# Stage-1 activation transposes for row tiles 4 to 15 moved from TensorE and PSUM to DMA transposes on the sync queue

A Trainium2 kernel in raw Bass, reviewed for correctness before it was run.

## The reference

~~~python
import numpy as np
import jax
import jax.numpy as jnp
def _softmax(x, axis=-1):
    return jax.nn.softmax(x, axis=axis)
def _gelu(x):
    return jax.nn.gelu(x, approximate=True)
def _silu(x):
    return jax.nn.silu(x)
def _sigmoid(x):
    return jax.nn.sigmoid(x)
def _layernorm(x, axis=-1, eps=1e-05):
    m = jnp.mean(x, axis=axis, keepdims=True)
    v = jnp.var(x, axis=axis, keepdims=True)
    return (x - m) / jnp.sqrt(v + eps)
def _scatter_add(tgt, idx, src, axis=0):
    return tgt.at[idx].add(src)
def _segment_sum(src, seg, n):
    return jax.ops.segment_sum(src, seg, n)
kernel_name = 'mk_flamingo_gated_d1_seqx_r2_b094e6'
def setup_inputs(seed: int=0):
    np.random.seed(seed)
    _w = jnp.asarray
    def _rec_inputs():
        import jax
        import jax.numpy as jnp
        _rk = jax.random.key(seed)
        x = -0.000125 + 0.9999 * jax.random.normal(jax.random.fold_in(_rk, 1), (2, 1024, 2048), jnp.float32)
        _lenS = 1024 - jax.random.randint(jax.random.fold_in(_rk, 7), (2,), 0, max(1, 1024 // 4) + 1, jnp.int32)
        _lenS2 = 2048 - jax.random.randint(jax.random.fold_in(_rk, 8), (2,), 0, max(1, 2048 // 4) + 1, jnp.int32)
        _ctx_4096P = jax.random.normal(jax.random.fold_in(_rk, 11), (2, 16, 2048), jnp.float32)
        _ctx_4096c = jax.random.dirichlet(jax.random.fold_in(_rk, 511), 0.3 * jnp.ones((16,), jnp.float32), (2, 2048))
        _ctx_4096t = jnp.einsum('bsk,bkd->bsd', _ctx_4096c, _ctx_4096P)
        _ctx_4096t = _ctx_4096t * jax.lax.rsqrt(jnp.mean(jnp.square(_ctx_4096t)) + 1e-12) * 0.953939
        ctx_4096 = -5.72187e-05 + 0.999849 * (_ctx_4096t + 0.3 * jax.random.normal(jax.random.fold_in(_rk, 611), (2, 2048, 2048), jnp.float32))
        _g = jax.random.normal(jax.random.fold_in(_rk, 9001), (2, 1), jnp.float32)
        _g = jnp.sign(_g) * jnp.maximum(jnp.abs(_g), 1.0) + (_g == 0) * 1.0
        g_xattn = _g[0]
        g_ffn = _g[1]
        return (x, ctx_4096, g_xattn, g_ffn)
    x, ctx_4096, g_xattn, g_ffn = _rec_inputs()
    def _L0_xattn_setup():
        import jax, jax.numpy as jnp
        import numpy as np
        QMIN = 0.0
        QMAX = 255.0
        def fake_quant(x, scale, zp):
            s = scale.reshape(())
            z = zp.reshape(())
            q = jnp.clip(jnp.round(x / s + z), QMIN, QMAX)
            return (q - z) * s
        key = jax.random.key(seed)
        k1, k2 = jax.random.split(key)
        B, M, K, N = (4, 1024, 2048, 2048)
        x1 = jax.random.normal(k1, (B, M, K), dtype=jnp.float32)
        x2 = jax.random.normal(k2, (B, K, N), dtype=jnp.float32)
        x1_scale = jnp.full((1,), 8.0 / 255.0, dtype=jnp.float32)
        x1_zp = jnp.full((1,), 128.0, dtype=jnp.float32)
        x2_scale = jnp.full((1,), 8.0 / 255.0, dtype=jnp.float32)
        x2_zp = jnp.full((1,), 128.0, dtype=jnp.float32)
        return {'x1': x1, 'x2': x2, 'x1_scale': x1_scale, 'x1_zp': x1_zp, 'x2_scale': x2_scale, 'x2_zp': x2_zp}
    _L0_xattn_all = _L0_xattn_setup()
    _L0_xattn_in = {k: v for k, v in _L0_xattn_all.items() if k in ('x1_scale', 'x1_zp', 'x2_scale', 'x2_zp')}
    del _L0_xattn_all
    def _L0_ffn_setup():
        import jax, jax.numpy as jnp
        import numpy as np
        NUM_EXPERTS = 4
        HIDDEN = 2048
        RANK = 8
        ALPHA = 8.0
        SCALE = ALPHA / RANK
        key = jax.random.key(seed)
        ks = jax.random.split(key, 6)
        B, T, H, E, R = (4, 2048, HIDDEN, NUM_EXPERTS, RANK)
        x = jax.random.normal(ks[0], (B, T, H), dtype=jnp.float32)
        W_up = jax.random.normal(ks[1], (H, H), dtype=jnp.float32) / np.sqrt(H)
        gate_w = jax.random.normal(ks[2], (E, H), dtype=jnp.float32) / np.sqrt(H)
        expert_bias = jnp.zeros((E,), dtype=jnp.float32)
        lora_A = jax.random.normal(ks[3], (E, R, H), dtype=jnp.float32) / np.sqrt(H)
        lora_B = jax.random.normal(ks[4], (E, H, R), dtype=jnp.float32) * 0.01
        return {'x': x, 'W_up': W_up, 'gate_w': gate_w, 'expert_bias': expert_bias, 'lora_A': lora_A, 'lora_B': lora_B}
    _L0_ffn_all = _L0_ffn_setup()
    _L0_ffn_in = {k: v for k, v in _L0_ffn_all.items() if k in ('W_up', 'gate_w', 'expert_bias', 'lora_A', 'lora_B')}
    del _L0_ffn_all
    return {'x': x, 'ctx_4096': ctx_4096, 'g_xattn': g_xattn, 'g_ffn': g_ffn, 'L0_xattn_x1_scale': _L0_xattn_in['x1_scale'], 'L0_xattn_x1_zp': _L0_xattn_in['x1_zp'], 'L0_xattn_x2_scale': _L0_xattn_in['x2_scale'], 'L0_xattn_x2_zp': _L0_xattn_in['x2_zp'], 'L0_ffn_W_up': _L0_ffn_in['W_up'], 'L0_ffn_gate_w': _L0_ffn_in['gate_w'], 'L0_ffn_expert_bias': _L0_ffn_in['expert_bias'], 'L0_ffn_lora_A': _L0_ffn_in['lora_A'], 'L0_ffn_lora_B': _L0_ffn_in['lora_B']}
def reference(x, ctx_4096, g_xattn, g_ffn, L0_xattn_x1_scale, L0_xattn_x1_zp, L0_xattn_x2_scale, L0_xattn_x2_zp, L0_ffn_W_up, L0_ffn_gate_w, L0_ffn_expert_bias, L0_ffn_lora_A, L0_ffn_lora_B):
    import jax
    import jax.numpy as jnp
    def _L0_xattn_ref(x1, x2, x1_scale, x1_zp, x2_scale, x2_zp):
        import jax, jax.numpy as jnp
        import numpy as np
        QMIN = 0.0
        QMAX = 255.0
        def fake_quant(x, scale, zp):
            s = scale.reshape(())
            z = zp.reshape(())
            q = jnp.clip(jnp.round(x / s + z), QMIN, QMAX)
            return (q - z) * s
        q1 = fake_quant(x1, x1_scale, x1_zp)
        q2 = fake_quant(x2, x2_scale, x2_zp)
        return jnp.matmul(q1, q2)
    def _L0_ffn_ref(x, W_up, gate_w, expert_bias, lora_A, lora_B):
        import jax, jax.numpy as jnp
        import numpy as np
        NUM_EXPERTS = 4
        HIDDEN = 2048
        RANK = 8
        ALPHA = 8.0
        SCALE = ALPHA / RANK
        B, T, H = x.shape
        E = gate_w.shape[0]
        x_flat = x.reshape(-1, H)
        logits = x_flat @ gate_w.T + expert_bias
        top1 = jnp.argmax(logits, axis=-1)
        one_hot = jax.nn.one_hot(top1, E, dtype=x_flat.dtype)
        base_out = jnp.einsum('bth,oh->bto', x, W_up)
        z = jnp.einsum('nh,erh->ner', x_flat, lora_A)
        d = jnp.einsum('ner,ehr->neh', z, lora_B) * SCALE
        delta = jnp.einsum('neh,ne->nh', d, one_hot)
        return base_out + delta.reshape(B, T, H)
    x = x + jnp.tanh(g_xattn[0]) * _L0_xattn_ref(_layernorm(x, axis=-1), ctx_4096, L0_xattn_x1_scale, L0_xattn_x1_zp, L0_xattn_x2_scale, L0_xattn_x2_zp)
    x = x + jnp.tanh(g_ffn[0]) * _L0_ffn_ref(_layernorm(x, axis=-1), L0_ffn_W_up, L0_ffn_gate_w, L0_ffn_expert_bias, L0_ffn_lora_A, L0_ffn_lora_B)
    return x
_drawn_inputs = setup_inputs
def setup_inputs(seed=0):
    import zlib
    import numpy as np
    out = dict(_drawn_inputs(seed))
    spreads = {'L0_ffn_expert_bias': (0.0, 0.8)}
    factors = {'L0_ffn_gate_w': 8.0, 'L0_ffn_lora_A': 8.0, 'L0_ffn_lora_B': 8.0}
    for name, (base, spread) in spreads.items():
        noise = np.random.default_rng([zlib.crc32(name.encode()), seed]).standard_normal(out[name].shape)
        drawn = base * np.exp(spread * noise) if base else spread * noise
        out[name] = jnp.asarray(drawn.astype(out[name].dtype))
    for name, factor in factors.items():
        out[name] = (out[name] * factor).astype(out[name].dtype)
    return out
~~~

## The kernel before

This version passed the check below.

Parts that the change does not touch are left out, as marked.

~~~python
import concourse.bass as bass
from concourse import mybir
from contextlib import ExitStack
F32, BF16, F16, I32, I16 = (mybir.dt.float32, mybir.dt.bfloat16, mybir.dt.float16, mybir.dt.int32,
                            mybir.dt.int16)
F32R = mybir.dt.float32r
ALU = mybir.AluOpType
ACT = mybir.ActivationFunctionType
AX = mybir.AxisListType
P = 128
MAGIC = float(2 ** 23)
EPS = 1e-5
HIGH = -4096
LINKS = 9
def build(nc, x, ctx, w, b_t, scal, out):
    ROWS, D = x.shape
    TILES = ROWS // P
    KT = D // P
    PER = TILES // 2
    NB = 512
    NCH = D // NB
    KG = 4
    CT = ctx.shape[0]
    CB = CT // 2
    E, R = 4, 8
    EXT = E + E * R
    ZR = 3 * E * R
    WC = D + EXT
    CUT = [0, 416, 832, 1248, 1666, WC]
    GROUP = 8
    XB = 5
    HEAD = 4
    KEEP = 4
    BY_PE = 2
    HALF = KT // 2
    SPARE = 5
    YS = 2.0 ** 9
    WS = 2.0 ** 14
    UN = 1.0 / (YS * WS)
# ... lines 40 to 42 left out
    wrow_d = nc.dram_tensor("w_back_row", (KT, P), F32).ap()
    h_t = nc.dram_tensor("h_scratch", (TILES - KEEP, P, D), F32).ap()
    order = [(t, n) for n in range(NCH) for t in range(HEAD)] + [
        (t, n) for t in range(HEAD, TILES) for n in range(NCH)]
    place = {tn: g for g, tn in enumerate(order)}
    ROT = (0, 1, 2, 3, 4, 7)
    es = ExitStack()
    with es:
        def sb(name, shape, dt):
            return es.enter_context(nc.sbuf_tensor(name, shape, dt))
        def sem(name):
            return es.enter_context(nc.semaphore(name))
        ARENA = 2 * KT * WC
        SHIFT = ARENA - CT * D
        arena = sb("arena", [P, ARENA], F16)
        X = sb("rows", [P, XB, D], F32)
        T = sb("normed", [P, WC], F32)
        HL = sb("halves", [P, 2, D], F16)
        YT = sb("rows_T", [P, 2, 2, KT, P], F16)
        S0 = sb("stage0", [P, WC], F32)
        with nc.sbuf_tensor("stage1", [P, WC], F32) as S1:
# ... lines 64 to 66 left out
        WR = S0[:, 0:D]
        arena_bf = arena[:, :].bitcast(BF16)
        arena_i16 = arena[:, :].bitcast(I16)
        q1T = YT[:, :, :, :, :].rearrange("p a h k m -> p (a h k m)").bitcast(BF16).rearrange(
            "p (b k m) -> p b k m", b=4, k=KT)
        def q1(t):
            return HL[:, t % 2, :].bitcast(BF16)
        def q1_i16(t):
            return HL[:, t % 2, :].bitcast(I16)
        def Q(b, n, kt):
            a = SHIFT + ((b * NCH + n) * KT + kt) * NB
            return arena_bf[:, a:a + NB]
        def Qc(c, integer=False):
            a = SHIFT + c * D
            return (arena_i16 if integer else arena_bf)[:, a:a + D]
        def early(i):
            a = SHIFT + CB * D + i * 2 * D
            return arena[:, a:a + 2 * D].bitcast(F32)
        def W(kt, half, a=0, b=WC):
            return arena[:, (2 * kt + half) * WC + a:(2 * kt + half) * WC + b]
        stage = [S0[:, 0:D], S1[:, 0:D], early(6), early(7)]
        def ctx_stage(c):
            if c < CB:
                return c % 8, early(c % 8), c - 8
            i = (c - CB) % 4 if c < CB + 12 else (c - CB) % 2
            return 8 + i, stage[i], {2: 14, 3: 15}.get(i) if c < CB + 4 else (c - 4 if c < CB + 14 else c - 2)
        loads_c = [[k for k in range(CT) if ctx_stage(k)[0] == i] for i in range(12)]
        wbuf = [T, S0, S1]
        W_LOADS = [(n, n % 3) for n in range(HALF)] + [
            (8, 2), (9, 0), (10, 1), (11, 2), (12, 0), (13, 1), (14, 2), (15, 1)] + [
            (8, 2), (9, 1), (10, 0), (11, 2), (12, 1), (13, 0), (14, 2), (15, 1)]
        def w_loaded(i):
            return 16 * sum(1 for n, k in W_LOADS[:i + 1] if k == W_LOADS[i][1])
        NS = 10
        sc = sb("scal", [P, NS], F32)
# ... lines 102 to 107 left out
        ln = sb("ln", [P, 2, 12], F32)
        rsum = sb("rsum", [P, 2], F32)
        wsum = sb("wsum", [P, KT], F32)
        wp = sb("wpow", [P, KT], F32)
        wa = sb("wscale", [P, KT], F32)
        wc = sb("wback", [P, KT], F32)
        rt = sb("route", [P, 3, E], F32)
        prio = sb("prio", [P, E], F32)
        rm = sb("route_max", [P, 2], F32)
        z0 = sb("z", [P, E * R], F32)
        zb = sb("z_stack", [P, 3, E * R], F32)
        zT = sb("z_stack_T", [ZR, P], F32)
        names = ("rs1 rs2 nrs1 c1 c2 m1 m2 dl1 dl2 tx tf coef cd ce pm PM rPM sc2 gs dh ct").split()
        V = {n: dv[:, i:i + 1] for i, n in enumerate(names)}
        s1, z1, s2, z2, gx, gf = (sc[:, i:i + 1] for i in range(6))
        bias_row = sc[:, 6:6 + E]
        def L(u, name):
            i = "mean var ve sd u au bu rstd nmr qn qs qb".split().index(name)
            return ln[:, u % 2, i:i + 1]
        bank = [es.enter_context(nc.psum_tensor(f"bank{i}", [P, NB], F32)) for i in range(8)]
        TR = [bank[5][:, :], bank[6][:, :]]
        ZP = bank[7][0:ZR, 0:P]
        s_scal = sem("scal_loaded"); s_braw = sem("b_loaded"); s_bhi = sem("b_high")
        s_bst = sem("b_stack_ready")
        s_x = [sem(f"row_tile_loaded{i}") for i in range(XB + 1)]
        s_st = [sem(f"row_tile_stored{i}") for i in range(XB + 1)]
        s_c = [sem(f"ctx_loaded{i}") for i in range(12)]
        s_w = [sem(f"w_loaded{i}") for i in range(3)]
        s_id = sem("constants_made"); s_idb = sem("ident_bf_made"); s_d1 = sem("delta1_parts_made"); s_dv = sem("derived_step"); s_tanh = sem("tanh_done")
        s_pool = sem("pool_step")
        s_bn = sem("bn_done"); s_ag = sem("aggr_done"); s_ve = sem("var_eps"); s_sd = sem("sd_done")
        s_nt = sem("newton_step"); s_sb = sem("quant_scale_ready"); s_norm = sem("normed")
        s_qi = sem("q1_rounded"); s_q1 = sem("q1_ready"); s_xp = sem("x_corrected"); s_rs = sem("row_term")
        s_tr = sem("transposed"); s_ev = sem("transposes_out")
        s_evb = sem("second_half_out")
        s_mm = sem("chunk_done"); s_epi = sem("chunk_out")
        s_cr = sem("ctx_rounded"); s_q2 = sem("ctx_ready")
        s_sum = sem("w_abs_sum"); s_wp = sem("w_pow"); s_wa = sem("w_scale"); s_hi = sem("w_high")
        s_lo = sem("w_ready")
        s_pm = sem("pow_max"); s_PM = sem("pow_max_all")
        s_yh = sem("y_high"); s_yl = sem("y_low"); s_yt = sem("yT_group"); s_ye = sem("yT_out")
        s_wc = sem("w_back_scale"); s_wr0 = sem("w_back_row_parked"); s_wr = sem("w_back_row_loaded")
        s_dt = sem("y_transposed_by_dma")
        s_m2 = sem("chunk2_done"); s_dl = sem("delta_done"); s_rt = sem("route_step"); s_zs = sem("z_stack_ready")
        s_zt = sem("z_transposed"); s_ze = sem("zT_ready"); s_e2 = sem("chunk2_out")
        block = es.enter_context(nc.Block())
        def turn(u):
            if u >= TILES:
                u -= KEEP
            return u if u < SPARE else u - 1
        def slot(u):
            return XB if u == SPARE else turn(u) % XB
        def nth(u):
            return 0 if u == SPARE else turn(u) // XB
        def Xc(u, a, b):
            return T[:, a:b] if u == SPARE else X[:, slot(u), a:b]
        def Xt(u):
            return Xc(u, 0, D)
        def loaded(u):
            return s_x[slot(u)], 16 * (nth(u) + 1)
        def stored(u):
            return s_st[slot(u)], 16 * (nth(u) + 1)
        def rows_of(s):
            return TILES - KEEP + s if s < KEEP else s - KEEP
        @block.sync
        def _(sp):
            def row(u):
                if nth(u) > 0:
                    sp.wait_ge(s_st[slot(u)], 16 * nth(u))
                if u >= TILES:
                    sp.wait_ge(*stored(u - TILES - KEEP))
                    src = h_t[u - TILES - KEEP]
                else:
                    src = x_t[u]
                sp.dma_start(Xt(u), src).then_inc(s_x[slot(u)], 16)
            def store(t):
                sp.wait_ge(s_epi, place[(t, NCH - 1)] + 1)
                sp.dma_start(h_t[t], Xt(t)).then_inc(s_st[slot(t)], 16)
            def ctx_tile(c):
                i, buf, frees = ctx_stage(c)
                if frees is not None and frees >= 0:
                    sp.wait_ge(s_cr, frees + 1)
                sp.dma_start(buf, ctx[c]).then_inc(s_c[i], 16)
            def load_w(i):
                n, k = W_LOADS[i]
                before = [j for j in range(i) if W_LOADS[j][1] == k]
                if not before:
                    if k:
                        sp.wait_ge(s_cr, CT)
                    else:
                        sp.wait_ge(*stored(SPARE))
                if before:
                    j = before[-1]
                    if HALF <= j < KT:
                        sp.wait_ge(s_sum, j + 1)
                    else:
                        sp.wait_ge(s_lo, j + 1 if j < HALF else j - HALF + 1)
                if i == KT + 2:
                    sp.wait_ge(s_yl, 1)
                sp.dma_start(wbuf[k][:, :], w_t[n]).then_inc(s_w[k], 16)
            sp.dma_start(sc[:, :], scal).then_inc(s_scal, 16)
            row(0)
            ctx_tile(0)
            row(1)
            for c in range(1, 4):
                ctx_tile(c)
            row(2)
            row(3)
            for c in range(4, 8):
                ctx_tile(c)
            row(4)
            for c in range(8, 10):
                ctx_tile(c)
            row(5)
            for c in (10, 11, 12, 13, 16, 17, 14, 15, 18, 19):
                ctx_tile(c)
            store(0)
            store(1)
            ctx_tile(20)
            ctx_tile(21)
            row(6)
            store(2)
            row(7)
            store(3)
            ctx_tile(22)
            row(8)
            ctx_tile(23)
            row(9)
            store(4)
            ctx_tile(24)
            ctx_tile(25)
            ctx_tile(26)
            row(10)
            store(5)
            ctx_tile(27)
            ctx_tile(28)
            ctx_tile(29)
            load_w(0)
            store(6)
            ctx_tile(30)
            ctx_tile(31)
            row(11)
            load_w(1)
            load_w(2)
            store(7)
            row(12)
            load_w(3)
            store(8)
            row(13)
            load_w(4)
            load_w(5)
            store(9)
            row(14)
            load_w(6)
            load_w(7)
            store(10)
            row(15)
            load_w(8)
            load_w(9)
            load_w(10)
            store(11)
            for i in range(11, KT + 2):
                load_w(i)
            row(TILES + KEEP)
            for i in range(KT + 2, KT + 8):
                load_w(i)
            sp.wait_ge(s_lo, 15)
            sp.dma_start(Braw, b_t).then_inc(s_braw, 16)
            sp.wait_ge(s_wc, 1)
            sp.dma_start(wrow_d.rearrange("k p -> p k"), wc[:, :],
                         allow_slow_non_contiguous=True).then_inc(s_wr0, 16)
            sp.wait_ge(s_wr0, 16)
            sp.wait_ge(s_lo, KT)
            sp.dma_start(WR, wrow_d.rearrange("k p -> (k p)").unsqueeze(0).to_broadcast([P, D])).then_inc(s_wr, 16)
            for s in range(BY_PE, TILES):
                if s + 3 < TILES:
                    row(TILES + s + 3)
                sp.wait_ge(s_yl, s + 1)
                sp.wait_ge(s_m2, 5 * (s - 1))
                sp.dma_start_transpose(YT[:, s % 2].rearrange("p h k m -> p (h k) m"),
                                       HL[:, :, :].rearrange("p h d -> p (h d)")).then_inc(s_dt, 16)
        @block.gpsimd
        def _(pool):
            for m in (idb, idh, idf):
                nc.gpsimd.memset(m[:, :], 0.0).then_inc(s_pool, 1)
            pool.wait_ge(s_pool, 3)
            nc.gpsimd.affine_select(out=idb[:, :], in_=idb[:, :], compare_op=ALU.not_equal, fill=1.0, base=0,
                                    pattern=[[-1, P]], channel_multiplier=1).then_inc(s_idb, 1)
            for m in (idh, idf):
                nc.gpsimd.affine_select(out=m[:, :], in_=m[:, :], compare_op=ALU.not_equal, fill=1.0, base=0,
                                        pattern=[[-1, P]], channel_multiplier=1).then_inc(s_id, 1)
            for e in range(E):
                nc.gpsimd.memset(prio[:, e:e + 1], float(E - e)).then_inc(s_id, 1)
            nc.gpsimd.memset(d1[:, :, :], 0.0).then_inc(s_id, 1)
            pool.wait_ge(s_pm, 1)
            nc.gpsimd.partition_all_reduce(V["PM"], V["pm"], P, bass.bass_isa.ReduceOp.max).then_inc(s_PM, 1)
        @block.scalar
        def _(act):
            A = nc.scalar.activation
            def sqrt(u):
                act.wait_ge(s_ve, u + 1)
                A(L(u, "sd"), L(u, "ve"), ACT.Sqrt).then_inc(s_sd, 1)
            def quant(t):
                act.wait_ge(s_sb, t + 1)
                if t >= 2:
                    act.wait_ge(s_tr, 2 * (t - 1))
                A(q1_i16(t), Xt(t), ACT.Relu, bias=L(t, "qb"), scale=L(t, "qs")).then_inc(s_qi, 1)
                with act.If_ne(flag2, 0):
                    act.wait_ge(s_q1, t + 1)
                    if t >= 1:
                        act.wait_ge(s_tr, 2 * t)
                    A(q1(t + 1), q1(t), ACT.Identity, accum_out=rsum[:, 0:1]).then_inc(s_rs, 1)
                    act.wait_ge(s_rs, 2 * t + 1)
                    A(rsum[:, 1:2], rsum[:, 0:1], ACT.Identity, bias=V["ce"], scale=V["cd"]).then_inc(s_rs, 1)
                    act.wait_ge(s_rs, 2 * t + 2)
                    A(Xt(t), Xt(t), ACT.Identity, bias=rsum[:, 1:2]).then_inc(s_xp, 1)
                with act.Else():
                    act.sem_inc(s_xp, 1)
            def evac(t):
                for g in range(1 if t < HEAD else 2):
                    act.wait_ge(s_tr, 2 * t + g + 1)
                    if t >= 4:
                        act.wait_ge(s_mm, place[(t - 4, NCH - 1)] + 1)
                    A(q1T[:, t % 4, GROUP * g:GROUP * (g + 1), :].rearrange("p k m -> p (k m)"),
                      TR[g].bitcast(BF16), ACT.Copy).then_inc(s_ev, 1)
            def ctx_round(c):
                i, buf, frees = ctx_stage(c)
                act.wait_ge(s_c[i], 16 * (loads_c[i].index(c) + 1))
                if c >= CB:
                    act.wait_ge(s_cr, CB if c < CB + 12 else CB + 12)
                A(Qc(c, True), buf, ACT.Relu, bias=z2, scale=V["rs2"]).then_inc(s_cr, 1)
            def abs_sum(n):
                k = W_LOADS[n][1]
                act.wait_ge(s_w[k], w_loaded(n))
                dst = wbuf[k][:, :]
                if n < HALF:
                    act.wait_ge(s_mm, NCH * PER)
                    dst = arena[:, n * 2 * WC:(n + 1) * 2 * WC].bitcast(F32)
                A(dst, wbuf[k][:, :], ACT.Abs, accum_out=wsum[:, n:n + 1]).then_inc(s_sum, 1)
            def w_high(n):
                i = n if n < HALF else n + HALF
                k = W_LOADS[i][1]
                act.wait_ge(s_wa, n + 1 if n < HALF else KT)
                act.wait_ge(s_w[k], w_loaded(i))
                if n >= HALF:
                    act.wait_ge(s_mm, NCH * TILES)
                A(W(n, 0), wbuf[k][:, :], ACT.Identity, scale=wa[:, n:n + 1]).then_inc(s_hi, 1)
            def y_high(s):
                act.wait_ge(s_norm, s + 1)
                if s == 0:
                    act.wait_ge(s_tr, 2 * TILES)
                elif s <= BY_PE:
                    act.wait_ge(s_yt, 4 * s)
                    act.wait_ge(s_yl, s)
                else:
                    act.wait_ge(s_dt, 16 * (s - BY_PE))
                u = TILES + s
                if s < BY_PE:
                    A(HL[:, 0, :], Xt(u), ACT.Identity, bias=L(u, "nmr"), scale=L(u, "rstd")).then_inc(s_yh, 1)
                else:
                    A(HL[:, 0, :], T[:, 0:D], ACT.Identity, scale=L(u, "rstd")).then_inc(s_yh, 1)
            def z_out(s):
                act.wait_ge(s_zt, s + 1)
                if s >= 1:
                    act.wait_ge(s_dl, 5 * s)
                A(zT[:, :].bitcast(F32R), ZP, ACT.Copy).then_inc(s_ze, 1)
            def store2(s):
                u = TILES + s
                act.wait_ge(s_e2, 5 * (s + 1))
                act.dma_start(o_t[rows_of(s)], Xt(u)).then_inc(s_st[slot(u)], 16)
            act.wait_ge(s_scal, 16)
            A(V["tx"], gx, ACT.Tanh).then_inc(s_tanh, 1)
            A(V["tf"], gf, ACT.Tanh).then_inc(s_tanh, 1)
            flag2 = act.alloc_register("delta2_bits")
            act.wait_ge(s_dv, 11)
            act.reg_load(flag2, V["dl2"][0:1, :].bitcast(I32))
            sqrt(0)
            quant(0)
            ctx_round(0)
            sqrt(1)
            evac(0)
            ctx_round(1)
            quant(1)
            ctx_round(2)
            ctx_round(3)
            sqrt(2)
            evac(1)
            quant(2)
            ctx_round(4)
            sqrt(3)
            evac(2)
            quant(3)
            ctx_round(5)
            evac(3)
            ctx_round(6)
            ctx_round(7)
            sqrt(4)
            ctx_round(8)
            quant(4)
            for c in range(9, 13):
                ctx_round(c)
            sqrt(5)
            for c in range(13, 16):
                ctx_round(c)
            quant(5)
            for c in range(16, 20):
                ctx_round(c)
            evac(4)
            def period(p, a, b, c):
                a()
                if p + 2 < TILES:
                    sqrt(p + 2)
                evac(p + 1)
                if p + 2 < TILES:
                    quant(p + 2)
                b()
                c()
            for p in range(4, 8):
                period(p, lambda: ctx_round(3 * p + 8), lambda: ctx_round(3 * p + 9), lambda: ctx_round(3 * p + 10))
            period(8, lambda: abs_sum(0), lambda: abs_sum(1), lambda: w_high(0))
            period(9, lambda: (abs_sum(2), w_high(1)), lambda: abs_sum(3), lambda: w_high(2))
            period(10, lambda: abs_sum(4), lambda: w_high(3), lambda: (abs_sum(5), w_high(4)))
            period(11, lambda: abs_sum(6), lambda: w_high(5), lambda: (abs_sum(7), w_high(6)))
            period(12, lambda: abs_sum(8), lambda: w_high(7), lambda: (abs_sum(9), abs_sum(10)))
            period(13, lambda: abs_sum(11), lambda: abs_sum(12), lambda: abs_sum(13))
            period(14, lambda: abs_sum(14), lambda: (sqrt(TILES), abs_sum(15)), lambda: y_high(0))
            sqrt(TILES + 1)
            for n in range(8, 14):
                w_high(n)
            y_high(1)
            for n in range(14, KT):
                w_high(n)
            z_out(0)
            for s in range(1, TILES - 1):
                store2(s - 1)
                z_out(s)
                sqrt(TILES + s + 1)
                y_high(s + 1)
            store2(TILES - 2)
            z_out(TILES - 1)
            store2(TILES - 1)
            for i in range(XB + 1):
                act.wait_ge(s_st[i], max(stored(u)[1] for u in range(2 * TILES) if slot(u) == i))
        @block.vector
        def _(dve):
            v = nc.vector
            steps = [0]
            def step(ins):
                steps[0] += 1
                ins.then_inc(s_dv, 1)
                dve.wait_ge(s_dv, steps[0])
            dve.wait_ge(s_scal, 16)
            step(v.reciprocal(V["rs1"], s1))
            step(v.reciprocal(V["rs2"], s2))
            step(v.tensor_scalar(V["nrs1"], V["rs1"], -1.0, None, ALU.mult))
# ... lines 463 to 480 left out
            def moments(u):
                if u < TILES + KEEP and u >= TILES:
                    dve.wait_ge(s_epi, place[(rows_of(u - TILES), NCH - 1)] + 1)
                else:
                    dve.wait_ge(*loaded(u))
                for i in range(4):
# ... lines 487 to 509 left out
            def norm(s):
# ... lines 511 to 519 left out
                elif s == 1:
                    dve.wait_ge(s_lo, 14)
                else:
                    dve.wait_ge(s_yl, s)
                    dve.wait_ge(s_bst, 2)
                if s < BY_PE:
                    v.tensor_scalar(T[:, 0:D], Xt(u), L(u, "mean"), L(u, "rstd"), ALU.subtract,
                                    ALU.mult).then_inc(s_norm, 1)
                else:
                    dve.wait_ge(s_wr, 16)
                    v.scalar_tensor_tensor(out=T[:, 0:D], in0=Xt(u), scalar=L(u, "mean"), in1=WR, op0=ALU.subtract,
                                           op1=ALU.mult).then_inc(s_norm, 1)
            def clip(t):
                dve.wait_ge(s_qi, t + 1)
                v.tensor_scalar(q1(t), q1_i16(t), 255.0, V["m1"], ALU.min, ALU.add).then_inc(s_q1, 1)
            def epi(t, n):
                g = place[(t, n)]
                dve.wait_ge(s_xp, t + 1)
                dve.wait_ge(s_mm, g + 1)
                xs = Xc(t, n * NB, (n + 1) * NB)
                v.scalar_tensor_tensor(out=xs, in0=bank[ROT[g % 6]][:, :], scalar=V["coef"], in1=xs,
                                       op0=ALU.mult, op1=ALU.add).then_inc(s_epi, 1)
            def evac_second(t):
                dve.wait_ge(s_tr, 2 * t + 2)
                v.tensor_copy(q1T[:, t % 4, GROUP:2 * GROUP, :].rearrange("p k m -> p (k m)"),
                              TR[1].bitcast(BF16)).then_inc(s_evb, 1)
            def ctx_clip(c):
                dve.wait_ge(s_cr, c + 1)
# ... lines 548 to 560 left out
            def w_low(n):
                k = W_LOADS[n if n < HALF else n + HALF][1]
                dve.wait_ge(s_hi, n + 1)
                v.scalar_tensor_tensor(out=W(n, 1), in0=wbuf[k][:, :], scalar=wa[:, n:n + 1],
                                       in1=W(n, 0), op0=ALU.mult, op1=ALU.subtract).then_inc(s_lo, 1)
            def y_low(s):
                dve.wait_ge(s_yh, s + 1)
                if s < BY_PE:
                    if s >= 1:
                        dve.wait_ge(s_yt, 4 * s)
                    v.tensor_tensor(HL[:, 1, :], T[:, 0:D], HL[:, 0, :], ALU.subtract).then_inc(s_yl, 1)
                else:
                    v.scalar_tensor_tensor(out=HL[:, 1, :], in0=T[:, 0:D], scalar=L(TILES + s, "rstd"), in1=HL[:, 0, :],
                                           op0=ALU.mult, op1=ALU.subtract).then_inc(s_yl, 1)
            def yT_out(s, g):
                dve.wait_ge(s_yt, 4 * s + g + 1)
                if s < 2:
                    dve.wait_ge(s_mm, place[(13 if s == 0 else 15, NCH - 1)] + 1)
                src = TR[g % 2].bitcast(F16).rearrange("p (h a m) -> p h a m", h=2, a=4)
                dst = YT[:, s % 2, :, 4 * g:4 * g + 4, :]
                back = wc[:, 4 * g:4 * g + 4].unsqueeze(1).unsqueeze(3).to_broadcast([P, 2, 4, P])
                v.tensor_tensor(dst, src, back, ALU.mult).then_inc(s_ye, 1)
            def route(s):
                base = LINKS * s
                G = bank[0][:, 0:E]
                Z = bank[0][:, E:EXT]
# ... lines 587 to 708 left out
            def scales():
                powers(HALF, KT)
                dve.wait_ge(s_wa, KT)
                v.tensor_reduce(V["pm"], wp[:, :], AX.X, ALU.max).then_inc(s_pm, 1)
            period(14, lambda: moments(TILES), lambda: norm(0), scales)
            epi(14, 3)
            moments(TILES + 1)
            y_low(0)
            epi(15, 0)
            dve.wait_ge(s_PM, 1)
            step(v.reciprocal(V["rPM"], V["PM"]))
            step(v.tensor_scalar(wc[:, :], wp[:, :], V["rPM"], None, ALU.mult))
            dve.sem_inc(s_wc, 1)
            step(v.tensor_scalar(V["sc2"], V["PM"], UN, None, ALU.mult))
            step(v.tensor_tensor(V["gs"], V["sc2"], V["tf"], ALU.mult))
            epi(15, 1)
            yT_out(0, 0)
            yT_out(0, 1)
            epi(15, 2)
            yT_out(0, 2)
            yT_out(0, 3)
            epi(15, 3)
            for n in range(8, 14):
                w_low(n)
            norm(1)
            w_low(14)
            w_low(15)
            y_low(1)
            b_stack()
            route(0)
            for g in range(4):
                yT_out(1, g)
            for c in range(5):
                epi2(0, c)
            for s in range(1, TILES):
                route(s)
                if s + 1 < TILES:
                    moments(TILES + s + 1)
                    norm(s + 1)
                    y_low(s + 1)
                for c in range(5):
                    epi2(s, c)
        @block.tensor
        def _(pe):
            mmul = nc.tensor.matmul
            def half_out(t, g):
                if g and t < HEAD:
                    pe.wait_ge(s_evb, t + 1)
                else:
                    pe.wait_ge(s_ev, t + 1 if t < HEAD else HEAD + 2 * (t - HEAD) + g + 1)
            def transposes(t):
                pe.wait_ge(s_q1, t + 1)
                for g in range(2):
                    if t >= 1:
                        half_out(t - 1, g)
                    for i in range(GROUP):
                        k = GROUP * g + i
                        mm = nc.tensor.transpose(TR[g].bitcast(BF16)[:, i * P:(i + 1) * P],
                                                 q1(t)[:, k * P:(k + 1) * P], idb[:, :])
                    mm.then_inc(s_tr, 1)
            def column_term(bk, b, n):
                for i in range(3):
                    for kt in range(KT):
                        mm = mmul(bk, d1[:, i, :], Q(b, n, kt), start=False, stop=(i == 2 and kt == KT - 1),
                                  skip_group_check=True)
                return mm
            def chunk(t, n, slow):
                g = place[(t, n)]
                b = t // PER
                bk = bank[ROT[g % 6]][:, :]
                if g >= 6:
                    pe.wait_ge(s_epi, g - 5)
                half_out(t, 0)
                half_out(t, 1)
                for kt in range(KT):
                    if t in (0, PER) and kt % KG == 0:
                        pe.wait_ge(s_q2, (b * NCH + n) * KG + kt // KG + 1)
                    mm = mmul(bk, q1T[:, t % 4, kt, :], Q(b, n, kt), start=(kt == 0),
                              stop=(kt == KT - 1 and not slow), skip_group_check=slow)
                if slow:
                    if g == 0:
                        pe.wait_ge(s_d1, 1)
                    mm = column_term(bk, b, n)
                mm.then_inc(s_mm, 1)
            def stage1(slow):
                for n in range(NCH):
                    for t in range(HEAD):
                        chunk(t, n, slow)
                        if n == 0 and t < HEAD - 1:
                            transposes(t + 1)
                        if n == NCH - 1 and t == 0:
                            transposes(HEAD)
                for t in range(HEAD, TILES):
                    for n in range(NCH):
                        chunk(t, n, slow)
                        if n == 0 and t + 1 < TILES:
                            transposes(t + 1)
                        if n == 1 and t == TILES - 1:
                            y_transposes(0, 0)
                            y_transposes(0, 1)
                        if n == 2 and t == TILES - 1:
                            y_transposes(0, 2)
                            y_transposes(0, 3)
            def y_transposes(s, g):
                if g == 0:
                    pe.wait_ge(s_yl, s + 1)
                if s == 0 and g < 2:
                    half_out(TILES - 1, g)
                else:
                    pe.wait_ge(s_ye, 4 * s + g - 1)
                for i in range(8):
                    h, k = i // 4, 4 * g + i % 4
                    mm = nc.tensor.transpose(TR[g % 2].bitcast(F16)[:, i * P:(i + 1) * P],
                                             HL[:, h, k * P:(k + 1) * P], idh[:, :])
                mm.then_inc(s_yt, 1)
            def products(s, c, kts, first):
                a, b = CUT[c], CUT[c + 1]
                for kt in kts:
                    for yh, wh in ((0, 0), (0, 1), (1, 0)):
                        mm = mmul(bank[c][:, 0:b - a], YT[:, s % 2, yh, kt, :], W(kt, wh, a, b),
                                  start=(first and kt == kts[0] and yh == 0 and wh == 0), stop=False,
                                  skip_group_check=True)
                return mm
            def lora(c):
                a, b = max(CUT[c], EXT), CUT[c + 1]
                mmul(bank[c][:, a - CUT[c]:b - CUT[c]], zT[:, :].bitcast(F32R), Bst[:, a - EXT:b - EXT],
                     start=False, stop=True, skip_group_check=True).then_inc(s_dl, 1)
            def z_transposes(s):
                pe.wait_ge(s_zs, s + 1)
                if s >= 1:
                    pe.wait_ge(s_ze, s)
                nc.tensor.transpose(ZP, zb[:, :, :].rearrange("p a b -> p (a b)"), idf[:, :]).then_inc(s_zt, 1)
            def free2(s, c):
                pe.wait_ge(s_e2, 5 * (s - 1) + c + 1)
            def tile2(s):
                if s < BY_PE:
                    pe.wait_ge(s_ye, 4 * s + 4)
                else:
                    pe.wait_ge(s_dt, 16 * (s - BY_PE + 1))
                for c in range(3):
                    free2(s, c)
                    products(s, c, range(KT), True).then_inc(s_m2, 1)
                    if c == 1:
                        z_transposes(s)
                pe.wait_ge(s_ze, s + 1)
                for c in range(3):
                    lora(c)
                free2(s, 3)
                products(s, 3, range(KT), True).then_inc(s_m2, 1)
                lora(3)
                free2(s, 4)
                products(s, 4, range(KT), True).then_inc(s_m2, 1)
                lora(4)
            flag1 = pe.alloc_register("delta1_bits")
            pe.wait_ge(s_dv, 7)
            pe.reg_load(flag1, V["dl1"][0:1, :].bitcast(I32))
            pe.wait_ge(s_idb, 1)
            transposes(0)
            with pe.If_ne(flag1, 0):
                stage1(True)
            with pe.Else():
                stage1(False)
            LATE = 11
            pe.wait_ge(s_ye, 4)
            pe.wait_ge(s_epi, NCH * TILES)
            for kt in range(LATE):
                pe.wait_ge(s_lo, kt + 1)
                for c in range(5):
                    products(0, c, [kt], kt == 0)
            pe.wait_ge(s_lo, KT)
            for c in range(5):
                products(0, c, range(LATE, KT), False).then_inc(s_m2, 1)
                if c == 1:
                    y_transposes(1, 0)
# ... lines 883 to 886 left out
            z_transposes(0)
            pe.wait_ge(s_ze, 1)
            pe.wait_ge(s_bst, 2)
            for c in range(5):
                lora(c)
            for s in range(1, TILES):
                tile2(s)
def kernel(x, ctx_4096, g_xattn, g_ffn, L0_xattn_x1_scale, L0_xattn_x1_zp, L0_xattn_x2_scale, L0_xattn_x2_zp,
# ... lines 895 to 899 left out
    B, S, D = x.shape
    E, R = L0_ffn_lora_A.shape[:2]
    arrays = {
# ... lines 903 to 907 left out
        "b_t": np.ascontiguousarray(np.tile(a(L0_ffn_lora_B).transpose(0, 2, 1).reshape(E * R, D), (3, 1))),
        "scal": np.ascontiguousarray(np.tile(np.concatenate([a(v).reshape(-1) for v in (
# ... lines 910 to 913 left out
    aps = {n: nc.dram_tensor(f"in_{n}", v.shape, mybir.dt.from_np(v.dtype), kind="ExternalInput").ap()
           for n, v in arrays.items()}
    out = nc.dram_tensor("out_0", (B * S, D), F32, kind="ExternalOutput").ap()
    build(nc, **aps, out=out)
    r = run_bass_kernel_spmd(nc, [{f"in_{n}": v for n, v in arrays.items()}], core_ids=[0])
    return r.results[0]["out_0"].reshape(B, S, D)
~~~

## The change

From row tile `HEAD` on, the quantised activations `q1(t)` are transposed by `dma_start_transpose` straight from `HL` into `q1T[:, t % 4]`. The PE no longer transposes them into `TR`, and ScalarE no longer copies them out. This frees PE slots between the chunks and removes two ScalarE evacuations per tile. A helper `turned(t)` gives the semaphore and count that mean "tile t is transposed", and `quant`, `chunk` and `y_high` wait on it.

~~~diff
--- before.py
+++ after.py
@@ -146,9 +146,9 @@
         s_lo = sem("w_ready")
         s_pm = sem("pow_max"); s_PM = sem("pow_max_all")
         s_yh = sem("y_high"); s_yl = sem("y_low"); s_yt = sem("yT_group"); s_ye = sem("yT_out")
         s_wc = sem("w_back_scale"); s_wr0 = sem("w_back_row_parked"); s_wr = sem("w_back_row_loaded")
-        s_dt = sem("y_transposed_by_dma")
+        s_dt = sem("y_transposed_by_dma"); s_dx = sem("q1_transposed_by_dma")
         s_m2 = sem("chunk2_done"); s_dl = sem("delta_done"); s_rt = sem("route_step"); s_zs = sem("z_stack_ready")
         s_zt = sem("z_transposed"); s_ze = sem("zT_ready"); s_e2 = sem("chunk2_out")
         block = es.enter_context(nc.Block())
         def turn(u):
@@ -168,8 +168,10 @@
         def stored(u):
             return s_st[slot(u)], 16 * (nth(u) + 1)
         def rows_of(s):
             return TILES - KEEP + s if s < KEEP else s - KEEP
+        def turned(t):
+            return (s_tr, 2 * (t + 1)) if t < HEAD else (s_dx, 16 * (t - HEAD + 1))
         @block.sync
         def _(sp):
             def row(u):
                 if nth(u) > 0:
@@ -182,8 +184,12 @@
                 sp.dma_start(Xt(u), src).then_inc(s_x[slot(u)], 16)
             def store(t):
                 sp.wait_ge(s_epi, place[(t, NCH - 1)] + 1)
                 sp.dma_start(h_t[t], Xt(t)).then_inc(s_st[slot(t)], 16)
+            def turn_q1(t):
+                sp.wait_ge(s_q1, t + 1)
+                sp.wait_ge(s_mm, place[(t - 4, NCH - 1)] + 1)
+                sp.dma_start_transpose(q1T[:, t % 4], q1(t)).then_inc(s_dx, 16)
             def ctx_tile(c):
                 i, buf, frees = ctx_stage(c)
                 if frees is not None and frees >= 0:
                     sp.wait_ge(s_cr, frees + 1)
@@ -220,9 +226,11 @@
                 ctx_tile(c)
             row(5)
             for c in (10, 11, 12, 13, 16, 17, 14, 15, 18, 19):
                 ctx_tile(c)
+            turn_q1(4)
             store(0)
+            turn_q1(5)
             store(1)
             ctx_tile(20)
             ctx_tile(21)
             row(6)
@@ -230,44 +238,56 @@
             row(7)
             store(3)
             ctx_tile(22)
             row(8)
+            turn_q1(6)
             ctx_tile(23)
             row(9)
             store(4)
             ctx_tile(24)
+            turn_q1(7)
             ctx_tile(25)
             ctx_tile(26)
             row(10)
             store(5)
             ctx_tile(27)
+            turn_q1(8)
             ctx_tile(28)
             ctx_tile(29)
             load_w(0)
             store(6)
             ctx_tile(30)
+            turn_q1(9)
             ctx_tile(31)
             row(11)
             load_w(1)
             load_w(2)
             store(7)
             row(12)
+            turn_q1(10)
             load_w(3)
             store(8)
             row(13)
+            turn_q1(11)
             load_w(4)
             load_w(5)
             store(9)
             row(14)
+            turn_q1(12)
             load_w(6)
             load_w(7)
             store(10)
             row(15)
+            turn_q1(13)
             load_w(8)
             load_w(9)
             load_w(10)
             store(11)
-            for i in range(11, KT + 2):
+            turn_q1(14)
+            load_w(11)
+            load_w(12)
+            turn_q1(15)
+            for i in range(13, KT + 2):
                 load_w(i)
             row(TILES + KEEP)
             for i in range(KT + 2, KT + 8):
                 load_w(i)
@@ -309,28 +329,25 @@
                 A(L(u, "sd"), L(u, "ve"), ACT.Sqrt).then_inc(s_sd, 1)
             def quant(t):
                 act.wait_ge(s_sb, t + 1)
                 if t >= 2:
-                    act.wait_ge(s_tr, 2 * (t - 1))
+                    act.wait_ge(*turned(t - 2))
                 A(q1_i16(t), Xt(t), ACT.Relu, bias=L(t, "qb"), scale=L(t, "qs")).then_inc(s_qi, 1)
                 with act.If_ne(flag2, 0):
                     act.wait_ge(s_q1, t + 1)
                     if t >= 1:
-                        act.wait_ge(s_tr, 2 * t)
+                        act.wait_ge(*turned(t - 1))
                     A(q1(t + 1), q1(t), ACT.Identity, accum_out=rsum[:, 0:1]).then_inc(s_rs, 1)
                     act.wait_ge(s_rs, 2 * t + 1)
                     A(rsum[:, 1:2], rsum[:, 0:1], ACT.Identity, bias=V["ce"], scale=V["cd"]).then_inc(s_rs, 1)
                     act.wait_ge(s_rs, 2 * t + 2)
                     A(Xt(t), Xt(t), ACT.Identity, bias=rsum[:, 1:2]).then_inc(s_xp, 1)
                 with act.Else():
                     act.sem_inc(s_xp, 1)
             def evac(t):
-                for g in range(1 if t < HEAD else 2):
-                    act.wait_ge(s_tr, 2 * t + g + 1)
-                    if t >= 4:
-                        act.wait_ge(s_mm, place[(t - 4, NCH - 1)] + 1)
-                    A(q1T[:, t % 4, GROUP * g:GROUP * (g + 1), :].rearrange("p k m -> p (k m)"),
-                      TR[g].bitcast(BF16), ACT.Copy).then_inc(s_ev, 1)
+                act.wait_ge(s_tr, 2 * t + 1)
+                A(q1T[:, t % 4, 0:GROUP, :].rearrange("p k m -> p (k m)"), TR[0].bitcast(BF16),
+                  ACT.Copy).then_inc(s_ev, 1)
             def ctx_round(c):
                 i, buf, frees = ctx_stage(c)
                 act.wait_ge(s_c[i], 16 * (loads_c[i].index(c) + 1))
                 if c >= CB:
@@ -354,9 +371,9 @@
                 A(W(n, 0), wbuf[k][:, :], ACT.Identity, scale=wa[:, n:n + 1]).then_inc(s_hi, 1)
             def y_high(s):
                 act.wait_ge(s_norm, s + 1)
                 if s == 0:
-                    act.wait_ge(s_tr, 2 * TILES)
+                    act.wait_ge(*turned(TILES - 1))
                 elif s <= BY_PE:
                     act.wait_ge(s_yt, 4 * s)
                     act.wait_ge(s_yl, s)
                 else:
@@ -411,14 +428,12 @@
                 ctx_round(c)
             quant(5)
             for c in range(16, 20):
                 ctx_round(c)
-            evac(4)
             def period(p, a, b, c):
                 a()
                 if p + 2 < TILES:
                     sqrt(p + 2)
-                evac(p + 1)
                 if p + 2 < TILES:
                     quant(p + 2)
                 b()
                 c()
@@ -751,12 +766,9 @@
         @block.tensor
         def _(pe):
             mmul = nc.tensor.matmul
             def half_out(t, g):
-                if g and t < HEAD:
-                    pe.wait_ge(s_evb, t + 1)
-                else:
-                    pe.wait_ge(s_ev, t + 1 if t < HEAD else HEAD + 2 * (t - HEAD) + g + 1)
+                pe.wait_ge(s_evb if g else s_ev, t + 1)
             def transposes(t):
                 pe.wait_ge(s_q1, t + 1)
                 for g in range(2):
                     if t >= 1:
@@ -777,10 +789,13 @@
                 b = t // PER
                 bk = bank[ROT[g % 6]][:, :]
                 if g >= 6:
                     pe.wait_ge(s_epi, g - 5)
-                half_out(t, 0)
-                half_out(t, 1)
+                if t < HEAD:
+                    half_out(t, 0)
+                    half_out(t, 1)
+                else:
+                    pe.wait_ge(*turned(t))
                 for kt in range(KT):
                     if t in (0, PER) and kt % KG == 0:
                         pe.wait_ge(s_q2, (b * NCH + n) * KG + kt // KG + 1)
                     mm = mmul(bk, q1T[:, t % 4, kt, :], Q(b, n, kt), start=(kt == 0),
@@ -795,15 +810,11 @@
                     for t in range(HEAD):
                         chunk(t, n, slow)
                         if n == 0 and t < HEAD - 1:
                             transposes(t + 1)
-                        if n == NCH - 1 and t == 0:
-                            transposes(HEAD)
                 for t in range(HEAD, TILES):
                     for n in range(NCH):
                         chunk(t, n, slow)
-                        if n == 0 and t + 1 < TILES:
-                            transposes(t + 1)
                         if n == 1 and t == TILES - 1:
                             y_transposes(0, 0)
                             y_transposes(0, 1)
                         if n == 2 and t == TILES - 1:
@@ -812,9 +823,9 @@
             def y_transposes(s, g):
                 if g == 0:
                     pe.wait_ge(s_yl, s + 1)
                 if s == 0 and g < 2:
-                    half_out(TILES - 1, g)
+                    half_out(HEAD - 1, g)
                 else:
                     pe.wait_ge(s_ye, 4 * s + g - 1)
                 for i in range(8):
                     h, k = i // 4, 4 * g + i % 4
~~~

## The check

The check is the build for the chip, then a run in the instruction-level simulator with its race detector on. The run must end, and the outputs must be finite and agree with the reference within bounds. The ways it can end:

A. it passes
B. a data race: two accesses to the same memory (SBUF, PSUM or DRAM) that nothing orders, a PSUM bank conflict among them
C. a semaphore race: a wait that different increments can meet, or an increment or clear that is not ordered with a wait and can change what the wait sees
D. deadlock or hang: instructions wait on each other for ever, whether the build finds the cycle, the simulator stops, or the run times out
E. NaN or inf turns up in an output or on the way
F. wrong values: finite, but they differ from the reference by more than the check allows
G. a read of memory that was never written or still holds another tile's data, or an access out of bounds
H. the build refuses the kernel: no space, an operand or instruction that the hardware rules do not allow, or a check of the builder such as low-precision accumulation
I. the chip stops the program with an error

## The review, before the run

**Layout and dtype.** `q1(t)` is `[128, 2048]` bf16 and `q1T[:, t % 4]` is `[128, 16, 128]` bf16. The second-stage DMA transpose already uses this form, with 32 blocks of fp16. Element `[p, k, m]` receives `q1[m, 128k + p]`, which is what the PE transposes produced. Safe.

**Overwriting `q1T`.** `turn_q1(t)` waits for `s_mm >= place[(t - 4, NCH - 1)] + 1`, the last chunk that reads that slot. For t = 4 this is place 12, so 13. That also orders it after the PE-path evacuation of tiles 0 to 3. `yT_out` waits for the last chunks of tiles 13 and 15. Safe.

**PSUM and old counts.** `s_tr` now ends at 8, `s_ev` at 4 and `s_evb` at 4. `half_out` is called only for t < `HEAD`, and for `HEAD - 1` before `y_transposes(0, 0)` and `(0, 1)`. Banks 5 and 6 are free by then. Safe.

**Deadlock on the in-order sync queue.**
- `turn_q1(4)` needs chunk (0,3) and hence ctx tiles 0 to 15, all issued earlier.
- `turn_q1(7)`, `(8)` and `(9)` stand after ctx 24, 27 and 30. ScalarE's `quant` in those periods follows only ctx 23, 26 and 29.
- `load_w(10)` needs `s_lo >= 8`, so `w_high(7)`, which follows `quant(14)`. That needs `turned(12)`, and in its `flag2` arm `turned(13)`, both issued earlier.
- `turn_q1(15)` follows `load_w(11)`, which `abs_sum(11)` needs before `quant(15)`.

No cycle is visible. The place of `clip` in the vector `period` is not shown, so a little risk remains.

**Reuse of `HL`.** `quant(t)` waits on `turned(t - 2)` and `y_high(0)` on `turned(15)`, which is 192, the full total. The slots are right if those waits mean what they say.

**`s_dx`, the place that deserves the least trust.** Twelve DMAs each add 16 to one semaphore, and consumers wait on intermediate values 16, 32, and so on. That is sound only if transpose t has completed before transpose t+1 is issued. Looking for that order:
- `turn_q1(5)` waits for `s_q1 >= 6` and `s_mm >= 14`.
- `s_mm = 14` is chunk (1,3), while the first chunk to wait on transpose 4 is (4,0), place 16.
- Before its write, the only transpose that `quant(5)` waits for is `turned(3)`, which is `s_tr >= 8`.
- `store(0)` between the two waits on `s_epi >= 13`.

None of these visible waits includes completion of transpose 4.

Going by the waits on `turned` and `s_mm` alone, the steady state is the same. `quant(t+1)` requires `turned(t-1)`, and the `s_mm` wait in `turn_q1(t+1)` is for chunk (t-3, 3). ScalarE quantises tile t+1 in period t-1, and the vector clip very likely follows there, before chunk (t,0). So at most two transposes are in flight if the waits on `turned` mean what they say, but two can be.

`s_dx >= 16` can therefore be met by, say, 8 increments from transpose 4 and 8 from transpose 5. Chunk (4,0) would then read `q1T[:, 0]` half written. `quant(6)` could overwrite `HL[:, 0, :]` while transpose 4 still reads it.

The Trainium skill's page "DMA: Bandwidth & Descriptors" says a DMA's 16 increments come from engines that finish independently. It says completion is not FIFO per issuing engine, and asks for one semaphore per in-flight slot. Sharing the SP queue thus does not make transpose t complete before transpose t+1's increments begin.

The rest of the kernel follows that rule. `s_x` and `s_st` are per slot, and `s_c` and `s_w` are per buffer. Each refill waits for the previous consumer. `s_dt` is shared, but `y_high` waits for the preceding transpose before the next can be issued. `s_dx` has no such chain. Two semaphores alternating by `t % 2` would fit, since `quant(t)` already waits for transpose t-2.

**Numerics.** A transpose moves bits exactly, so a correctly ordered run keeps its values.

If the detector treats one queue's completions as ordered, the run passes. It could also report the resulting unordered `q1T` access as a data race.

A 0.20, B 0.09, C 0.60, D 0.05, E 0.01, F 0.02, G 0.01, H 0.02, I 0.00

Forecast: C

## The result

The version failed with a semaphore race.

~~~text
SemaphoreRace: PE (I-7453) waits for semaphore $170 q1_transposed_by_dma >= 16, which can be met by SP (I-91) (incremented it to 16) and also by SP (I-96) (incremented it to 32): on hardware the wait may pass after either.
~~~

## The repair

A later version passed the same check. Against the failing version:

~~~diff
--- before.py
+++ after.py
@@ -141,19 +141,19 @@
         s_tr = sem("transposed"); s_ev = sem("transposes_out")
         s_evb = sem("second_half_out")
         s_mm = sem("chunk_done"); s_epi = sem("chunk_out")
         s_cr = sem("ctx_rounded"); s_q2 = sem("ctx_ready")
         s_sum = sem("w_abs_sum"); s_wp = sem("w_pow"); s_wa = sem("w_scale"); s_hi = sem("w_high")
         s_lo = sem("w_ready")
         s_pm = sem("pow_max"); s_PM = sem("pow_max_all")
         s_yh = sem("y_high"); s_yl = sem("y_low"); s_yt = sem("yT_group"); s_ye = sem("yT_out")
         s_wc = sem("w_back_scale"); s_wr0 = sem("w_back_row_parked"); s_wr = sem("w_back_row_loaded")
-        s_dt = sem("y_transposed_by_dma"); s_dx = sem("q1_transposed_by_dma")
+        s_dt = sem("y_transposed_by_dma"); s_dx = [sem(f"q1_transposed_by_dma{i}") for i in range(2)]
         s_m2 = sem("chunk2_done"); s_dl = sem("delta_done"); s_rt = sem("route_step"); s_zs = sem("z_stack_ready")
         s_zt = sem("z_transposed"); s_ze = sem("zT_ready"); s_e2 = sem("chunk2_out")
         block = es.enter_context(nc.Block())
         def turn(u):
             if u >= TILES:
                 u -= KEEP
             return u if u < SPARE else u - 1
         def slot(u):
             return XB if u == SPARE else turn(u) % XB
@@ -164,37 +164,37 @@
         def Xt(u):
             return Xc(u, 0, D)
         def loaded(u):
             return s_x[slot(u)], 16 * (nth(u) + 1)
         def stored(u):
             return s_st[slot(u)], 16 * (nth(u) + 1)
         def rows_of(s):
             return TILES - KEEP + s if s < KEEP else s - KEEP
         def turned(t):
-            return (s_tr, 2 * (t + 1)) if t < HEAD else (s_dx, 16 * (t - HEAD + 1))
+            return (s_tr, 2 * (t + 1)) if t < HEAD else (s_dx[t % 2], 16 * ((t - HEAD) // 2 + 1))
         @block.sync
         def _(sp):
             def row(u):
                 if nth(u) > 0:
                     sp.wait_ge(s_st[slot(u)], 16 * nth(u))
                 if u >= TILES:
                     sp.wait_ge(*stored(u - TILES - KEEP))
                     src = h_t[u - TILES - KEEP]
                 else:
                     src = x_t[u]
                 sp.dma_start(Xt(u), src).then_inc(s_x[slot(u)], 16)
             def store(t):
                 sp.wait_ge(s_epi, place[(t, NCH - 1)] + 1)
                 sp.dma_start(h_t[t], Xt(t)).then_inc(s_st[slot(t)], 16)
             def turn_q1(t):
                 sp.wait_ge(s_q1, t + 1)
                 sp.wait_ge(s_mm, place[(t - 4, NCH - 1)] + 1)
-                sp.dma_start_transpose(q1T[:, t % 4], q1(t)).then_inc(s_dx, 16)
+                sp.dma_start_transpose(q1T[:, t % 4], q1(t)).then_inc(s_dx[t % 2], 16)
             def ctx_tile(c):
                 i, buf, frees = ctx_stage(c)
                 if frees is not None and frees >= 0:
                     sp.wait_ge(s_cr, frees + 1)
                 sp.dma_start(buf, ctx[c]).then_inc(s_c[i], 16)
             def load_w(i):
                 n, k = W_LOADS[i]
                 before = [j for j in range(i) if W_LOADS[j][1] == k]
                 if not before:
~~~

## Why

**The fault.** In the failing version `turn_q1(t)` starts a transpose with `sp.dma_start_transpose(q1T[:, t % 4], q1(t)).then_inc(s_dx, 16)`. All twelve transposes, for tiles 4 to 15, add to the single semaphore `s_dx`. Consumers wait for a running total, `(s_dx, 16 * (t - HEAD + 1))`. A total of 16 identifies tile 4 only if transpose 4 has completed before transpose 5 is issued.

The message can be matched to tiles by counting. The sync queue reaches `turn_q1(4)` first and `turn_q1(5)` second. The increment to 16 (I-91) is therefore tile 4's and the increment to 32 (I-96) is tile 5's. On PE, a wait for `s_dx >= 16` arises only from `pe.wait_ge(*turned(t))` in `chunk` with t = 4, since 16 * (4 - 4 + 1) = 16. Four chunks of tile 4 issue that wait, and the message does not say which one I-7453 belongs to.

No printed wait orders I-91's completion before I-96, and the tool found no such order:

- Between the two on the sync queue stands `store(0)`, which waits for `s_epi >= 13`.
- `turn_q1(5)` waits for `s_q1 >= 6`. That needs `quant(5)`, whose waits before the write are `s_sb >= 6` and `turned(3)`, that is `s_tr >= 8`.
- `turn_q1(5)` also waits for `s_mm >= 14`, since `place[(1, 3)]` is 13. The first chunk that waits on transpose 4 is (4,0), at place 16.
- `s_dx` is new in this change, so no line left out of the listing can wait on it directly. A left-out line of the vector block could still have put `clip(5)` behind `epi(4, 0)`, and so behind chunk (4,0)'s wait; the tool's report speaks against that.
- ScalarE first waits for 16 either in `quant(6)` or in the `flag2` arm of `quant(5)`. The latter stands behind `act.wait_ge(s_q1, t + 1)`, so it cannot hold back `s_q1` reaching 6.

Both transposes can be in flight together, and parts of either one's increments can make up the 16. The waits on `turned` and `s_mm` alone leave the same room between later neighbours t and t+1. Before its write, the only transpose that `quant(t + 1)` waits for is `turned(t - 1)`, and the `s_mm` wait in `turn_q1(t + 1)` is for chunk (t-3, 3).

**The repair.** Three edits work together. `s_dx` becomes a pair of semaphores, `turn_q1` increments `s_dx[t % 2]`, and `turned` returns `(s_dx[t % 2], 16 * ((t - HEAD) // 2 + 1))`.

Neighbouring tiles no longer share a semaphore. Tiles t and t+2 still do, but an existing chain orders them:

1. `quant(t + 2)` waits on `turned(t)`.
2. `clip(t + 2)` waits on `s_qi`.
3. `turn_q1(t + 2)` waits on `s_q1 >= t + 3`.

For tile 4, `s_dx[0]` must hold its full 16 before `quant(6)` can run, and so before transpose 6 can be issued. This cures the fault and does more than silence the check, because each count now belongs to one finished transfer. The diff holds no other edits.

**Not settled.** After the repair, the only transpose count that `y_high(0)` waits for is `s_dx[1] >= 96`, tile 15's. The old 192 covered tile 14 as well. One order that keeps tile 14's read of `HL[:, 0, :]` ahead of that write runs through lines partly left out, and the repaired version passed the race detector. The message also does not show whether the failing run computed wrong values.

## On a chip

Yes, it could do harm: if transposes 4 and 5 overlap, chunk (4,0) could read a partly written `q1T[:, 0]`, and `quant(6)` could overwrite `HL[:, 0, :]` while transpose 4 still reads it. This rests on the Trainium skill's page "DMA: Bandwidth & Descriptors", which says that the engines of a DMA finish independently and reports stale data on trn2 when two DMAs in flight shared a semaphore. How often the two would overlap in this kernel was not run.

## The review in hindsight

The forecast was right. The deciding step took the first pair of transposes and listed every wait between them, ending with "None of these visible waits includes completion of transpose 4." In that list it placed the first chunk to wait on transpose 4 at place 16, behind the `s_mm >= 14` that releases transpose 5. The tool named the same pair of totals, 16 and 32.

The comparison with `s_dt`, where `y_high` supplies the missing chain, separated a safe shared semaphore from an unsafe one. The suggested pair alternating by `t % 2` is the repair that passed.

One doubt could be closed by reading only in part. The word "visible" leaves room for a wait in the lines left out. `s_dx` was introduced by this diff, so none of those lines can wait on it directly, but the unprinted place of `clip(5)` among the vector engine's `epi` calls could have supplied the order through `s_mm`. The tool's report settled that.

## What to carry to other kernels

When a DMA replaces an in-order engine as the producer, a running total that was sound on one semaphore may no longer be sound. For each pair of successive DMAs on one semaphore with a consumer that waits on the intermediate value between them, find the wait that makes the first one's full count arrive before the second is issued; sharing an issuing queue does not supply it. If n transfers can be in flight and consumers wait on intermediate values, use at least n semaphores in rotation, and check that the transfer that reuses a semaphore is issued only after a wait on that semaphore's previous full count.
